# A change to a kernel

A Trainium2 kernel in raw Bass. Each change is traced through the code before it is run; then its result is given, and at the end why.

## The inputs

From the reference program:

~~~python
kernel_name = 'mk_seq_preln_d1_jaxref_r4_d938a2'
_drawn_inputs = setup_inputs
def setup_inputs(seed: int=0):
    np.random.seed(seed)
    _w = jnp.asarray
    def _L0_attn_setup():
        import jax, jax.numpy as jnp
        import numpy as np
        H = 1024
        D = H // 4
        key = jax.random.key(seed)
        k1, k2, k3, k4, k5 = jax.random.split(key, 5)
        x = jax.random.normal(k1, (4, 1024, H), dtype=jnp.float32)
        s_in = 1.0 / np.sqrt(H)
        Wqkv = jax.random.normal(k2, (H, 3 * D), dtype=jnp.float32) * s_in
        bqkv = jax.random.normal(k3, (3 * D,), dtype=jnp.float32) * 0.01
        Wo = jax.random.normal(k4, (D, H), dtype=jnp.float32) * (1.0 / np.sqrt(D))
        bo = jax.random.normal(k5, (H,), dtype=jnp.float32) * 0.01
        return {'x': x, 'Wqkv': Wqkv, 'bqkv': bqkv, 'Wo': Wo, 'bo': bo}
    _L0_attn_in = _L0_attn_setup()
    def _L0_ffn_setup():
        import jax, jax.numpy as jnp
        import numpy as np
        HID, INT, LAT, NE, K = (1024, 2048, 512, 8, 2)
        LN_EPS = 1e-05
        def _layernorm(x, gamma, beta):
            mu = jnp.mean(x, axis=-1, keepdims=True)
            var = jnp.var(x, axis=-1, keepdims=True)
            return (x - mu) * jax.lax.rsqrt(var + LN_EPS) * gamma + beta
        key = jax.random.key(seed)
        ks = jax.random.split(key, 8)
        s = lambda d: 1.0 / np.sqrt(d)
        return {'hidden_states': jax.random.normal(ks[0], (4, 512, HID), jnp.float32), 'gate_w': jax.random.normal(ks[1], (HID, NE), jnp.float32) * s(HID), 'up_w': jax.random.normal(ks[2], (HID, INT), jnp.float32) * s(HID), 'down_w': jax.random.normal(ks[3], (INT, HID), jnp.float32) * s(INT), 'fc1_w': jax.random.normal(ks[4], (HID, LAT), jnp.float32) * s(HID), 'fc2_w': jax.random.normal(ks[5], (LAT, HID), jnp.float32) * s(LAT), 'expert_w': jax.random.normal(ks[6], (LAT, LAT), jnp.float32), 'ln_gamma': jnp.ones((HID,), jnp.float32), 'ln_beta': jnp.zeros((HID,), jnp.float32)}
    _L0_ffn_in = _L0_ffn_setup()
    _d = {'L0_attn_x': _L0_attn_in['x'], 'L0_attn_Wqkv': _L0_attn_in['Wqkv'], 'L0_attn_bqkv': _L0_attn_in['bqkv'], 'L0_attn_Wo': _L0_attn_in['Wo'], 'L0_attn_bo': _L0_attn_in['bo'], 'L0_ffn_gate_w': _L0_ffn_in['gate_w'], 'L0_ffn_up_w': _L0_ffn_in['up_w'], 'L0_ffn_down_w': _L0_ffn_in['down_w'], 'L0_ffn_fc1_w': _L0_ffn_in['fc1_w'], 'L0_ffn_fc2_w': _L0_ffn_in['fc2_w'], 'L0_ffn_expert_w': _L0_ffn_in['expert_w'], 'L0_ffn_ln_gamma': _L0_ffn_in['ln_gamma'], 'L0_ffn_ln_beta': _L0_ffn_in['ln_beta']}
    _x0 = _d['L0_attn_x']
    _d['L0_attn_x'] = jax.random.normal(jax.random.fold_in(jax.random.key(seed), 1), (2, 2048, 1024), dtype=_x0.dtype)
    del _x0
    return _d
def setup_inputs(seed=0):
    import zlib
    import numpy as np
    out = dict(_drawn_inputs(seed))
    spreads = {'L0_ffn_ln_gamma': (1.0, 0.2), 'L0_ffn_ln_beta': (0.0, 0.1)}
    factors = {'L0_attn_bqkv': 4.043, 'L0_attn_bo': 5.323}
    for name, (base, spread) in spreads.items():
        noise = np.random.default_rng([zlib.crc32(name.encode()), seed]).standard_normal(out[name].shape)
        drawn = base * np.exp(spread * noise) if base else spread * noise
        out[name] = jnp.asarray(drawn.astype(out[name].dtype))
    for name, factor in factors.items():
        out[name] = (out[name] * factor).astype(out[name].dtype)
    return out
~~~

## The kernel

This version passes the check below. Parts that the changes do not touch are left out, as marked.

~~~python
import concourse.bass as bass
from concourse import mybir
from contextlib import ExitStack
F32 = mybir.dt.float32
F16 = mybir.dt.float16
BF16 = mybir.dt.bfloat16
U32 = mybir.dt.uint32
ALU = mybir.AluOpType
ACT = mybir.ActivationFunctionType
AX = mybir.AxisListType
RMAX = bass.bass_isa.ReduceOp.max
HI, LO = 0, 1
PRODUCTS = ((HI, HI), (HI, LO), (LO, HI))
P = 128
BANK = 512
# ... lines 16 to 37 left out
class Steps:
    def __init__(self, eng, sem):
        self.eng, self.sem, self.base, self.n = eng, sem, 0, 0
    def done(self, instruction):
        instruction.then_inc(self.sem, 1)
        self.n += 1
    def wait(self):
        self.eng.wait_ge(self.sem, self.base + self.n)
    def hold(self, held):
        held(self.sem, self.base + self.n)
# ... lines 48 to 55 left out
    last = None
# ... lines 57 to 89 left out
KB = 1024
AT = dict(
# ... lines 92 to 105 left out
BANK_QK, BANK_V = 0, 4
BANK_S, BANK_O, BANK_Y = 0, 4, 5
BANKS_F, BANKS_U, BANK_G, BANKS_R = (7, 0), (0, 1, 2, 3), 7, (7, 0, 1, 2, 3, 4, 5, 6)
def attention_inputs(nc, ctx, dm, dram, keep):
    TOK, S, H, D, TB, TILES = (dm[n] for n in ("TOK", "S", "H", "D", "TB", "TILES"))
    KC = H // P
    NBLK = TOK // TB
    NQK = 2 * D // P
    assert NQK == TILES and H == 2 * BANK and NBLK % 2 == 0 and NBLK >= 4
    place, scales, consts, graw, amall = (keep[n] for n in ("place", "scales", "consts", "graw", "amall"))
    sb = lambda n, s, d: ctx.enter_context(nc.sbuf_tensor("a_" + n, s, d))
    sem = lambda n: ctx.enter_context(nc.semaphore("a_" + n))
# ... lines 118 to 150 left out
    part = sb("part", [P, 8], F32)
# ... lines 152 to 158 left out
    bank, pV = keep["bank"], keep["psum"][:, BANK_V:BANK_V + TILES, 0:D]
    bias_in, gate_in = sem("bias_in"), sem("gate_in")
    wraw_in = [sem(f"wraw_in{n}") for n in range(4)]
    x_in = [sem(f"x_in{t}") for t in range(TILES)]
# ... lines 163 to 166 left out
    normed, hn_hi, hn_ready = sem("normed"), sem("hn_hi"), sem("hn_ready")
# ... lines 168 to 191 left out
    def sync_program(sync):
        hold = Holder(sync, held_sp)
        for t in range(2):
            sync.dma_start(x[:, t, :], x_d[0, t]).then_inc(x_in[t], 16)
# ... lines 196 to 206 left out
        def send_block(b, u, last):
# ... lines 208 to 210 left out
            for t in range(TILES):
                send_tile(b, u, t)
                if not last:
                    sync.dma_start(x[:, t, :], x_tile(b + 1, t)).then_inc(x_in[t], 16)
        def send_first():
            for t in range(2):
                send_tile(0, 0, t)
            for t in range(2, TILES):
                sync.dma_start(x[:, t, :], x_d[0, t]).then_inc(x_in[t], 16)
            for t in range(2):
                sync.dma_start(x[:, t, :], x_d[1, t]).then_inc(x_in[t], 16)
            sync.dma_start(graw[:], dram["gate_w"].rearrange("(c p) n -> p c n", p=P)).then_inc(gate_in, 16)
            for t in range(2, TILES):
                send_tile(0, 0, t)
                sync.dma_start(x[:, t, :], x_d[1, t]).then_inc(x_in[t], 16)
# ... lines 226 to 232 left out
    def pool_program(pool):
        def lo_tile(b, t):
            pool.wait_ge(hn_hi, TILES * b + t + 1)
            pool.tensor_tensor(hn[:, t % 2, LO, :], x[:, t, :], hn[:, t % 2, HI, :], ALU.subtract
                               ).then_inc(hn_ready, 1)
        for t in range(2):
            lo_tile(0, t)
        pool.wait_ge(hn_ready, TILES)
# ... lines 241 to 245 left out
    def act_program(act):
# ... lines 247 to 274 left out
        for c in range(2, 4):
            act.wait_ge(wraw_in[c], 16)
            nc.scalar.activation(wsq[:, w_chunk(c), :], wraw[:, w_chunk(c), :], ACT.Square, scale=0.5,
                                 accum_out=part[:, c:c + 1]).then_inc(w_squared, 1)
# ... lines 279 to 317 left out
    def evac_v_block(dve, steps, b):
        dve.wait_ge(v_ready, TILES * b + TILES)
        dve.scalar_tensor_tensor(v32, pV, 2.0 ** -QKV_SHIFT,
                                 brow.rearrange("p (a n) -> p a n", a=1).to_broadcast([P, TILES, D]),
                                 ALU.mult, ALU.add).then_inc(v_free, 1)
# ... lines 323 to 350 left out
    def pe_last(pe, t):
        if t == 0:
            pe.wait_ge(v_free, NBLK)
        v_tiles(pe, NBLK - 1, 1, ((0, 1), (2,), (3,))[t])
    def dve_program(dve):
        steps = Steps(dve, dve_steps)
        hold = Holder(dve, held_dve)
# ... lines 358 to 361 left out
        def norm_stats(b, t):
            m = mv[:, t % 2, :]
            dve.wait_ge(x_in[t], 16 * (b + 1))
# ... lines 365 to 367 left out
            dve.bn_aggr(m, stats[:]).then_inc(var_ready, 1)
# ... lines 369 to 390 left out
        dve.tensor_copy(part16[:, 0:1], part[:, 6:7]).then_inc(bound_part, 1)
# ... lines 392 to 405 left out
        def rows_lo(t):
            dve.wait_ge(hn_hi, t + 1)
            dve.tensor_tensor(hn[:, t % 2, LO, :], x[:, t, :], hn[:, t % 2, HI, :], ALU.subtract).then_inc(hn_ready, 1)
# ... lines 409 to 415 left out
        dve.wait_ge(hn_ready, 2)
# ... lines 417 to 461 left out
    def pe_program(pe):
        def first_block():
# ... lines 464 to 473 left out
            for half in range(2):
                tiles = range(2 * half, 2 * half + 2)
                cols = slice(2 * half * P, (2 * half + 2) * P)
# ... lines 477 to 499 left out
                for c in range(NQK):
                    products(nc, bank(BANK_QK + c)[:, cols], lambda a, k: wq[:, a, k, c * P:(c + 1) * P],
                             lambda a, k: hT[:, 0, a, k, cols], KC).then_inc(qk_ready, 1)
        def block_body(b, u, last=False):
            halves = 2 if b == 1 else 1
            for half in range(halves):
                for t in range(TILES * half // halves, TILES * (half + 1) // halves):
                    pe.wait_ge(hT_in[u][t], 32 * (b // 2 + 1))
                cols = slice(TB * half // halves, TB * (half + 1) // halves)
                for c in range(NQK):
                    if half == 0:
                        pe.wait_ge(qk_free, 2 * (NQK * b + c + 1))
                    mm = products(nc, bank(BANK_QK + c)[:, cols], lambda a, k: wq[:, a, k, c * P:(c + 1) * P],
                                  lambda a, k: hT[:, u, a, k, cols], KC)
                    if half == halves - 1:
                        mm.then_inc(qk_ready, 1)
# ... lines 516 to 532 left out
def attention(nc, ctx, dm, dram, keep, inputs, mix):
    TOK, S, H, D, NE = (dm[n] for n in ("TOK", "S", "H", "D", "NE"))
# ... lines 535 to 538 left out
    HALVES = H // BANK
# ... lines 540 to 545 left out
    place, scales, consts, graw, gate, amall = (keep[n] for n in ("place", "scales", "consts", "graw", "gate", "amall"))
    sb = lambda n, s, d: ctx.enter_context(nc.sbuf_tensor("b_" + n, s, d))
    sem = lambda n: ctx.enter_context(nc.semaphore("b_" + n))
# ... lines 549 to 577 left out
    bank = keep["bank"]
# ... lines 579 to 585 left out
    x_in = [sem(f"x_in{n}") for n in range(4)]
# ... lines 587 to 593 left out
    x1_d = dram["x1"].rearrange("(g t p) h -> g t p h", t=2, p=P)
# ... lines 595 to 610 left out
    def sync_program(sync):
        hold = Holder(sync, held_sp)
        for n in range(4):
            sync.sem_inc(x1_out[n], 16)
        def step(s):
# ... lines 616 to 623 left out
            for n in (r - 1,) if s < SCORES - 1 else (r - 1, r) if s == SCORES - 1 else (r,):
                if n >= 0:
                    hold(x1_ready, n + 1)
                    sync.dma_start(tile(x1_d, n // 2, n % 2), xr[:, n % 4, :]).then_inc(x1_out[n % 4], 16)
            if 0 <= v < SCORES:
                hold(x1_out[v % 4], 16 * (v // 4 + 1))
                sync.dma_start(xr[:, v % 4, :], tile(x_d, v // 2, v % 2)).then_inc(x_in[v % 4], 16)
# ... lines 631 to 714 left out
    def dve_program(dve):
        steps = Steps(dve, dve_steps)
        dve.sem_inc(p_free, 1)
        dve.sem_inc(o_split, 1)
        dve.sem_inc(y_free, HALVES)
# ... lines 720 to 773 left out
        def add_bias(r):
            row = xr[:, r % 4, :]
            if r == 0:
                dve.wait_ge(bo_in, 16)
            dve.wait_ge(y_free, HALVES * (r + 2))
            dve.tensor_tensor(row, row, bo, ALU.add).then_inc(x1_ready, 1)
        def step(s):
# ... lines 781 to 813 left out
            if r >= 0:
                dve.wait_ge(x_in[r % 4], 16 * (r // 4 + 1))
                for h in range(HALVES):
                    half = xr[:, r % 4, h * BANK:(h + 1) * BANK]
                    dve.wait_ge(y_ready, HALVES * r + h + 1)
                    dve.scalar_tensor_tensor(half, bank(BANK_Y + h), consts[:, C_Y:C_Y + 1], half,
                                             ALU.mult, ALU.add).then_inc(y_free, 1)
# ... lines 821 to 830 left out
    def pe_program(pe):
# ... lines 832 to 835 left out
        def step(s):
# ... lines 837 to 839 left out
            if s < SCORES:
                batch = g // PER_BATCH
                for j in range(SB):
# ... lines 843 to 845 left out
                    products(nc, bank(BANK_S + j),
                             lambda a, c: scores_of(0, a, c, batch, (g % PER_BATCH) * R + t * P, P),
                             lambda a, c: scores_of(1, a, c, batch, j * BANK, BANK), DC).then_inc(s_ready, 1)
                if s < 3:
                    inputs.pe_last(pe, s)
            if r >= 0:
# ... lines 852 to 854 left out
                for h in range(HALVES):
                    pe.wait_ge(y_free, HALVES * r + h + 1)
                    products(nc, bank(BANK_Y + h), lambda a, c: OT[:, p % 2, a, c, r % 2 * P:(r % 2 + 1) * P],
                             lambda a, c: wo[:, a, c, h * BANK:(h + 1) * BANK], DC).then_inc(y_ready, 1)
# ... lines 859 to 876 left out
def mixture(nc, ctx, dm, dram, keep):
    TOK, S, H, TB, TILES, INT, LAT, NE = (dm[n] for n in ("TOK", "S", "H", "TB", "TILES", "INT", "LAT", "NE"))
    KC, JU, JL, LC = H // P, INT // P, LAT // P, LAT // P
    NBLK, HALVES = TOK // TB, H // BANK
    PAIRS = TOK // (2 * P)
    FUSED = LC * HALVES
    CP, LP = JU // 2, JL // 2
    UP = CP + LP
    HT, HALF = TILES // 2, TB // 2
    RING = len(RING_AT)
# ... lines 887 to 889 left out
    per_m = lambda i: chunks(i) // 2
# ... lines 891 to 893 left out
    U_SLOTS = PER_U * UP
    slots = lambda i: U_SLOTS + 7 * per_m(i)
    KH = KC // 2
    assert HALVES == 2 and TILES == 4 and NE == 8 and JL == 4 and KH * P == BANK
    place, consts, scales, gate, bank, psum = (keep[n] for n in ("place", "consts", "scales", "gate", "bank", "psum"))
# ... lines 899 to 901 left out
    sb = lambda n, s, d: ctx.enter_context(nc.sbuf_tensor("c_" + n, s, d))
    sem = lambda n: ctx.enter_context(nc.semaphore("c_" + n))
# ... lines 904 to 906 left out
    OWN, SUM = 3, 4
    M1, M2, M6, M7, M5, M3, M4 = range(7)
    LEFT = {M1: A11 - 1, M2: A12 - 1, M3: OWN + S4, M4: A22 - 1, M5: OWN + S1, M6: OWN + S2, M7: OWN + S3}
    RIGHT = {M1: B11, M2: B21, M3: B22, M4: T4, M5: T1, M6: T2, M7: T3}
# ... lines 911 to 913 left out
    U_LOADS = (slice(V11, Z2 + 1, Z2 - V11), slice(V12, Z3 + 1, Z3 - V12), slice(Z1, Z1 + 1), slice(V22, Z4 + 1, Z4 - V22))
    U_PRODUCTS = (((G11, 0), (Y2, 1)), ((G21, 0), (Y3, 1)), ((Y1, 0),), ((Y4, 1), (G22, 0)))
    ring = [place(at, [2 * 2 * BANK], F16) for at in RING_AT]
    w1 = [w.rearrange("p (h a k n) -> p h a k n", h=2, a=2, n=P) for w in ring]
    w2 = [w.rearrange("p (h a n) -> p h a n", h=2, a=2) for w in ring]
    pairs = [place(at, [2, 2, BANK], F32) for at in PAIRS_AT]
    units = [place(at, [2, 2, BANK], F16) for at in UNITS_AT]
# ... lines 921 to 924 left out
    rS = [rS_up[:, c] for c in range(CP)] + [rS_lat[:, c] for c in range(LP)]
    rP = place(AT["c_rS"], [CP, 2, 4, HALF], F16)
    lat = place(AT["c_lat"], [JL, 2, TB], F16)
    wlat = place(AT["c_wlat"], [LC, HALVES, 2, BANK], F16)
    wlat_row = [place(AT["c_wlat"] + 4 * KB * c, [2 * H], F16) for c in range(LC)]
    route_row = place(AT["c_route"], [TB], F32)
    acc = place(AT["c_acc"], [TILES, H], F32)
# ... lines 932 to 935 left out
    eT = place(AT["c_eT"], [2, LC, LAT], F16)
    c2 = place(AT["c_c2"], [LC, 2, H], F16)
    m32 = place(AT["c_m32"], [2, BANK], F32)
    x0 = place(AT["c_x0"], [2, H], F32)
    hn0 = place(AT["c_hn0"], [2, 2, H], F16)
# ... lines 941 to 946 stand in the diff
    g16 = sb("g16", [P, G_ROWS, 2 * NE], F32)
    lg = sb("lg", [P, G_ROWS, NE], F32)
    top = sb("top", [P, TILES, 8], F32)
    route = sb("route", [P, TILES], F32)
    rsum = sb("rsum", [P, TILES], F32)
    stats = sb("stats", [P, 2, 6], F32)
# ... lines 953 to 965 stand in the diff
    u_half = lambda p, q: u_bank(p, q).rearrange("p (c n) -> p c n", c=2)
    pG = bank(BANK_G)[:, 0:G_ROWS * 2 * NE].rearrange("p (t e) -> p t e", t=G_ROWS)
    gate_rows = lambda i: TILES if first_turn(i) else G_ROWS
    e_in, c2_in, gb_in = sem("e_in"), sem("c2_in"), sem("gb_in")
    pair_in = [sem(f"pair_in{s}") for s in range(len(PAIRS_AT))]
# ... lines 971 to 973 left out
    bank_done, acc_copied = sem("bank_done"), sem("acc_copied")
    slot_moved = [sem(f"slot_moved{s}") for s in range(RING)]
    x_in = [sem(f"x_in{s}") for s in range(2)]
    hT_in = [sem(f"hT_in{t}") for t in range(TILES)]
    hS_in = sem("hS_in")
    xres_in = [sem(f"xres_in{s}") for s in range(2)]
    xres_summed = sem("xres_summed")
    out_sent = [sem(f"out_sent{t}") for t in range(TILES)]
    var_ready, std_ready, normed, hn_hi, hn_ready = (sem(n) for n in (
        "var_ready", "std_ready", "normed", "hn_hi", "hn_ready"))
    yvar_ready, ystd_ready, out_ready = sem("yvar_ready"), sem("ystd_ready"), sem("out_ready")
    f_ready, f_free, f_split = sem("f_ready"), sem("f_free"), sem("f_split")
    slot_used, u_free, u_two, u_added = sem("slot_used"), sem("u_free"), sem("u_two"), sem("u_added")
    squared, own_hi, own_lo, summed, sum_hi, sum_lo = (sem(n) for n in (
        "squared", "own_hi", "own_lo", "summed", "sum_hi", "sum_lo"))
    lat_split, m1_copied, d_added, rt_ready, rt_added, route_out, route_in = (sem(n) for n in (
        "lat_split", "m1_copied", "d_added", "rt_ready", "rt_added", "route_out", "route_in"))
# ... lines 991 to 993 left out
    x1_d = dram["x1"].rearrange("(b t p) h -> b t p h", t=TILES, p=P)
# ... lines 995 to 1003 left out
    R_TILES = TILES * HALVES
# ... lines 1005 to 1010 left out
    assert len(STAGE_OF) == FIRST_PAIRS and len(UNIT_OF) == 2 * FIRST_PAIRS
# ... lines 1012 to 1018 left out
    earlier = lambda table, n: [k for k in range(n) if table[k] == table[n]]
# ... lines 1020 to 1024 left out
    r_order = lambda i: D0_LAST if i == 0 else (2, 3, 0, 1)
    R_EARLY = 2
    PARTS = (OWN, SUM, OWN, SUM)
    d_slot = lambda i, m, q: U_SLOTS + m * per_m(i) + q
    use_of = lambda i, n: n if first_turn(i) else FIRST_SLOTS + through(i, slots(1), slots(MERGED)) + n
    used_up_to = lambda i, n: use_of(i, n) + 1
# ... lines 1031 to 1036 left out
    added_by = lambda i: through(i, 7, 9)
    halves_done = lambda i: R_TILES - 1 + through(i, 0, 2)
    slot_of = lambda i, n: use_of(i, n) % RING
# ... lines 1040 to 1075 left out
    def split_hi(act, n):
        p = n // 2
        act.wait_ge(pair_in[STAGE_OF[p]], 32 * (len(earlier(STAGE_OF, p)) + 1))
        if n >= RING:
            act.wait_ge(slot_used, n - RING + 1)
# ... lines 1081 to 1111 left out
    def load_slot(sync, i, n):
# ... lines 1113 to 1118 left out
        else:
            m, q = (n - U_SLOTS) // per_m(i), (n - U_SLOTS) % per_m(i)
            sync.dma_start(ring[s].rearrange("p (c n) -> p c n", c=2), ws_2[RIGHT[m], :, 2 * q:2 * q + 2, :]
                           ).then_inc(slot_moved[s], 16)
    def send(sync, hold, b, r):
        at, n, q = OWN * (r % 2), PARTS[r], r // 2
        for a, ready in ((HI, hn_hi), (LO, hn_ready)):
# ... lines 1126 to 1129 left out
    def sync_before(sync):
        for t in range(2):
            sync.dma_start(x0[:, t, :], x1_d[0, t]).then_inc(x_in[t], 16)
    def sync_ahead(sync, n):
        hold = Holder(sync, held_sp)
        if n < TILES:
            for a, ready in ((HI, hn_hi), (LO, hn_ready)):
                hold(ready, n + 1)
                sync.dma_start_transpose(hT[:, a, :, n * P:(n + 1) * P], hn0[:, n % 2, a, :]).then_inc(hT_in[n], 16)
        if n < 2:
            sync.dma_start(x0[:, n, :], x1_d[0, n + 2]).then_inc(x_in[n], 16)
# ... lines 1141 to 1153 left out
        hold = Holder(sync, held_sp)
# ... lines 1155 to 1160 left out
    def sync_program(sync):
        hold = Holder(sync, held_sp)
        for v, n in ((gamma, "ln_gamma"), (beta, "ln_beta")):
            sync.dma_start(v, dram[n].rearrange("(a n) -> a n", a=1).to_broadcast([P, H])).then_inc(gb_in, 16)
        for t in range(TILES):
            sync.sem_inc(out_sent[t], 16)
# ... lines 1167 to 1172 stand in the diff
            sync.dma_start(out_d[i, t], acc[:, t, :]).then_inc(out_sent[t], 16)
        def rows(b, q):
            for s in range(2):
                sync.dma_start(x[:, 2 * s:2 * s + 2, :].rearrange("p h n -> p (h n)"), x1_d[b, ORDER[2 * q + s]]
                               ).then_inc(x_in[s], 16)
# ... lines 1178 to 1182 left out
        def refill(i, n):
            hold(slot_used, used_up_to(i, n))
            if first_turn(i):
                hold(slot_moved[slot_of(i, n)], moved_up_to(i, n))
# ... lines 1187 to 1189 left out
            elif i < NBLK - 1:
                load_slot(sync, i + 1, ahead - end)
        def first_body():
            rows(1, 0)
            for p in range(FIRST_PAIRS):
# ... lines 1195 to 1207 left out
                if p == PARTS_AT[0]:
                    hold(slot_used, PLAIN_TILES)
# ... lines 1210 to 1213 left out
                if p == FIRST_PAIRS - 1:
                    for s in range(UNIT_SEMS):
                        hold(unit_out[s], units_out(s, 2 * IN_TIME))
                    for u in range(2):
                        residual(0, u)
# ... lines 1219 to 1230 left out
            for q in range(2):
                residual(0, 2 + q)
                store(0, q)
        def body(i, last):
            if not last:
                hold(hn_ready, TILES * i + TILES)
                rows(i + 1, 0)
            for n in range(slots(i)):
# ... lines 1239 to 1256 left out
                        hold(unit_out[s], units_out(s, ALL_UNITS) + 16)
                first = d_slot(i, M1, per_m(i))
                if n in (first, first + 2):
                    residual(i, (n - first) // 2)
                if not merged(i) and n in (slots(i) - 3, slots(i) - 1):
# ... lines 1262 to 1270 stand in the diff
                        send(sync, hold, i + 1, 0)
                    if n == first - 1:
                        send(sync, hold, i + 1, 1)
                        rows(i + 1, 1)
                    if n in (d_slot(i, M7, 1), d_slot(i, M5, 1)):
                        send(sync, hold, i + 1, 2 if n == d_slot(i, M7, 1) else 3)
        first_body()
        for i in range(1, NBLK):
            body(i, i == NBLK - 1)
        store(NBLK - 1, 2)
        t = r_order(NBLK - 1)[TILES - 1]
        for h, cols in enumerate((cols2, cols1)):
            hold(out_ready, TILES * NBLK + 2 + h)
            sync.dma_start(out_d[NBLK - 1, t][:, cols], acc[:, t, cols]).then_inc(out_sent[t], 16)
        for n in range(TILES):
            hold(out_sent[n], 16 * (NBLK + 1 + (n == t)))
    def pool_program(pool):
        def differences(b, q):
            at = differences_from(b) + SUM * q
            pool.wait_ge(hn_ready, TILES * b + 2 * q + 1)
# ... lines 1291 to 1296 left out
        def pair_sums(p):
# ... lines 1298 to 1300 left out
            if p < UP:
                pool.tensor_tensor(x1, x0, x1, ALU.add).then_inc(pair_summed, 1)
# ... lines 1303 to 1314 left out
        def latent_sums(q):
# ... lines 1316 to 1320 left out
            for u in range(2):
                part = wlat[:, q + LP * u]
                pool.tensor_tensor(w[:, u], part[:, :, HI, :], part[:, :, LO, :], ALU.add).then_inc(pair_summed, 1)
# ... lines 1324 to 1338 left out
        def body(i, last):
# ... lines 1340 to 1343 left out
            def sums_of(c, half):
                r, s = r32[:, c % 2], s32[c % 2]
                if half == 0:
                    pool.wait_ge(squared, owned(i) + c + 1)
                    pool.wait_ge(sum_lo, summed_parts(i) + c + 1)
                    pool.tensor_tensor(s[:, S1], r[:, A21], r[:, A22], ALU.add).then_inc(summed, 1)
# ... lines 1350 to 1355 left out
            for p in range(UP):
# ... lines 1357 to 1360 left out
                pool.tensor_tensor(r[:, 1], r[:, 1], r[:, 0], ALU.add).then_inc(u_two, 1)
# ... lines 1362 to 1365 left out
                    sums_of(UP - 1, half)
            if not last:
                for q in range(2):
                    differences(i + 1, q)
                    if i == 1:
                        latent_sums(q)
# ... lines 1372 to 1379 stand in the diff
        act.wait_ge(var_ready, n + 1)
        nc.scalar.activation(std[:], mv[:, 1:2], ACT.Sqrt, bias=epsc[:, 0:1], scale=2.0 ** (-2 * FF_SHIFT)
                             ).then_inc(std_ready, 1)
    def act_mid(act, n, t):
        if n < TILES and t == 0:
            sqrt_tile(act, n)
# ... lines 1386 to 1397 left out
    def act_program(act):
# ... lines 1399 to 1403 left out
        def part(b, r):
# ... lines 1405 to 1422 left out
        def out_std(i):
            for t in range(TILES):
                act.wait_ge(yvar_ready, TILES * i + t + 1)
                nc.scalar.activation(ystd[:], ymv[:, 1:2], ACT.Sqrt, bias=epsc[:, 1:2],
                                     scale=consts[:, C_SQUARE:C_SQUARE + 1]).then_inc(ystd_ready, 1)
        def first_body():
            gate_logits(0)
            for p in range(FIRST_PAIRS):
                if p < CP:
                    act.wait_ge(own_lo, p + 1)
                for u in range(2):
                    n = 2 * p + u
                    if p < CP:
                        act.wait_ge(slot_used, n + 1)
                        nc.scalar.activation(p32[:, p % 2].rearrange("p (u h) n -> p u (h n)", u=2)[:, u],
                                             bank(BANKS_U[n % 4]), ACT.Relu, scale=2.0 ** -UP_SHIFT).then_inc(u_free, 1)
                    elif p < UP:
                        act.wait_ge(slot_used, n + 1)
# ... lines 1441 to 1467 left out
            for n in range(R_TILES):
                t, h = D0_LAST[n // HALVES], n % HALVES
                if n < R_TILES - 1:
                    act.wait_ge(bank_done, n + 1)
                else:
                    act.wait_ge(slot_used, FIRST_SLOTS)
# ... lines 1474 to 1477 left out
        def body(i, last):
            def own_parts(c):
# ... lines 1480 to 1484 left out
                nc.scalar.activation(rS[c][:, HI, 0:OWN, :], r32[:, c % 2, 4 - OWN:, :], ACT.Copy).then_inc(own_hi, 1)
            def sum_parts(c):
                act.wait_ge(summed, sums_done(i) + 4 * c + 4)
                nc.scalar.activation(rS[c][:, HI, OWN:, :], s32[c % 2], ACT.Copy).then_inc(sum_hi, 1)
            def copy_first(p):
# ... lines 1490 to 1502 left out
                act.wait_ge(slot_used, used_up_to(i, PER_U * p))
# ... lines 1504 to 1539 left out
            act.wait_ge(slot_used, used_up_to(i, d_slot(i, M1, per_m(i)) - 1))
            for t in range(HT, TILES):
                act.wait_ge(out_sent[t], 16 * (i + 1))
            nc.scalar.activation(c12, product_banks(M1), ACT.Copy).then_inc(m1_copied, 1)
# ... lines 1544 to 1557 left out
    NORM, NORM_S, ROUTE, OUT = 4, 3, 2 + TILES + 1, 5
    BEFORE = 2
    def norm_stats(dve, steps, wait, rows):
# ... lines 1561 to 1564 left out
        dve.bn_aggr(mv[:], stats[:]).then_inc(var_ready, 1)
    def norm_rows(dve, steps, t):
# ... lines 1567 to 1574 left out
        dve.tensor_tensor(hn0[:, s, LO, :], x0[:, s, :], hn0[:, s, HI, :], ALU.subtract).then_inc(hn_ready, 1)
    def dve_before(dve):
        steps = Steps(dve, dve_steps)
# ... lines 1578 to 1587 left out
        steps = Steps(dve, dve_steps)
# ... lines 1589 to 1595 left out
    def dve_fuse(dve, start, end):
        steps = Steps(dve, dve_steps)
# ... lines 1598 to 1606 left out
        assert steps.n == end - start
    def dve_route(dve, steps, i):
        hold = Holder(dve, held_dve)
        dve.wait_ge(g_free, i + 2)
        if first_turn(i):
            for t in range(0, TILES, HT):
                at = slice(t, t + HT)
                steps.done(dve.tensor_tensor(lg[:, at], g16[:, at, 0:NE], g16[:, at, NE:2 * NE], ALU.add))
        else:
            steps.link(dve.tensor_tensor(lg[:], g16[:, :, 0:NE], g16[:, :, NE:2 * NE], ALU.add))
            halves = lg[:, 0:TILES].rearrange("p (h u) e -> p h u e", h=2)
            shared = lg[:, TILES:].rearrange("p (h u) e -> p h u e", h=1).to_broadcast([P, 2, HT, NE])
            steps.done(dve.tensor_tensor(halves, halves, shared, ALU.add))
        steps.hold(hold)
        for t in range(TILES):
            steps.done(dve.max(top[:, t, :], lg[:, t, :]))
        steps.wait()
        steps.link(dve.tensor_tensor(rsum[:], top[:, :, 0:1].rearrange("p t a -> p (t a)"),
                                     top[:, :, 1:2].rearrange("p t a -> p (t a)"), ALU.add))
        shift = ROUTE_SHIFT if merged(i) else ROUTE_SHIFT + ROUTED_LAT_SHIFT - LAT_SHIFT
        dve.tensor_scalar(route[:], rsum[:], 2.0 ** -shift, None, ALU.mult).then_inc(route_ready, 1)
    def dve_program(dve):
        steps = Steps(dve, dve_steps)
# ... lines 1630 to 1634 left out
        PER_BLOCK = ROUTE + TILES * (NORM_S + OUT)
        def next_stats(i, s):
            steps.at(start + i * PER_BLOCK + NORM_S * s + (ROUTE if s >= 2 or merged(i) else 0))
            norm_stats(dve, steps, (x_in[s % 2], 16 * (2 * (i + 1) + s // 2 + 1)),
# ... lines 1639 to 1644 left out
            dve.tensor_scalar(rows, rows, mv[:, 0:1], rstd[:], ALU.subtract, ALU.mult).then_inc(normed, 1)
        def next_part(i, r):
            n = PARTS[r]
            dve.wait_ge(hn_hi, TILES * (i + 1) + r + 1)
            dve.tensor_tensor(hn[:, LO, 0:n], x[:, 4 - n:], hn[:, HI, 0:n], ALU.subtract).then_inc(hn_ready, 1)
        def routing(i, last):
# ... lines 1651 to 1661 stand in the diff
                        dve.wait_ge(acc_copied, n + 1)
                    if not merged(i):
                        dve.wait_ge(rt_ready, R_TILES * i + n + 1)
                        dve.scalar_tensor_tensor(part, bank(BANKS_R[n]), route[:, t:t + 1], part, ALU.mult, ALU.add
                                                 ).then_inc(rt_added, 1)
# ... lines 1667 to 1673 stand in the diff
                dve.wait_ge(ystd_ready, TILES * i + q + 1)
                steps.link(dve.reciprocal(yrstd[:], ystd[:]))
# ... lines 1676 to 1688 stand in the diff
        def first_body():
            for p in range(FIRST_PAIRS):
                for u in range(2):
                    n = 2 * p + u
                    if CP <= p < UP:
# ... lines 1694 to 1722 left out
            routed(0, False, range(1))
            next_part(0, 3)
            routed(0, False, range(1, TILES))
        def body(i, last):
            def own_parts(c):
                dve.wait_ge(own_hi, owned(i) + c + 1)
                dve.tensor_tensor(rS[c][:, LO, 0:OWN, :], r32[:, c % 2, 4 - OWN:, :], rS[c][:, HI, 0:OWN, :], ALU.subtract
                                  ).then_inc(own_lo, 1)
            def sum_parts(c):
                dve.wait_ge(sum_hi, summed_parts(i) + c + 1)
                dve.tensor_tensor(rS[c][:, LO, OWN:, :], s32[c % 2], rS[c][:, HI, OWN:, :], ALU.subtract
# ... lines 1734 to 1740 left out
            for p in range(UP):
# ... lines 1742 to 1750 left out
                dve.wait_ge(slot_used, used_up_to(i, PER_U * p + 1))
# ... lines 1752 to 1754 left out
                dve.wait_ge(slot_used, used_up_to(i, PER_U * p + 2))
                dve.scalar_tensor_tensor(r[:, 0:2], u_half(p, 2)[:, 0:1].to_broadcast([P, 2, HALF]), 2.0 ** -shift, odd,
                                         ALU.mult, ALU.add).then_inc(u_added, 1)
# ... lines 1758 to 1760 left out
                dve.wait_ge(slot_used, used_up_to(i, PER_U * p + 3))
                dve.scalar_tensor_tensor(ends, u_half(p, 3), 2.0 ** -shift, ends, ALU.mult, ALU.add).then_inc(u_added, 1)
# ... lines 1763 to 1794 left out
            def product(m):
                dve.wait_ge(slot_used, used_up_to(i, d_slot(i, m, per_m(i)) - 1))
                return product_banks(m)
            dve.wait_ge(m1_copied, i)
            dve.tensor_tensor(c11, c12, product(M2), ALU.add).then_inc(d_added, 1)
# ... lines 1800 to 1804 left out
            dve.tensor_tensor(c12, c12, product(M6), ALU.add).then_inc(d_added, 1)
# ... lines 1806 to 1810 left out
            added = added_by(i)
            dve.wait_ge(d_added, added + 2)
            for t in range(HT):
                dve.wait_ge(out_sent[t], 16 * (i + 1))
            dve.tensor_tensor(c21, c12, product(M7), ALU.add).then_inc(d_added, 1)
            dve.wait_ge(d_added, added + 3)
            dve.tensor_tensor(c22, c21, product(M5), ALU.add).then_inc(d_added, 1)
            dve.tensor_tensor(c12, c12, product_banks(M5), ALU.add).then_inc(d_added, 1)
            if i == 1:
                for k in range(2 * LAT_PAIRS[1], 2 * LAT_PAIRS[1] + 2):
                    latent_unit_lo(dve, k)
            dve.wait_ge(d_added, added + 5)
            if merged(i):
                for m, first_tile, cols, op in ((M3, HT, cols2, ALU.add), (M4, 0, cols1, ALU.subtract)):
# ... lines 1825 to 1830 stand in the diff
                        else:
                            source = product(m)
                        part = acc[:, first_tile + u, cols]
# ... lines 1834 to 1839 stand in the diff
            routed(i, last, range(R_EARLY))
            dve.tensor_tensor(c21, c21, product(M4), ALU.subtract).then_inc(d_added, 1)
            dve.wait_ge(d_added, added + 7)
            routed(i, last, range(R_EARLY, TILES))
        first_body()
        turns(body)
    def pe_fuse(pe, start, end, scores_read):
        pe.wait_ge(e_in, 16 * 2 * LC)
        pe.wait_ge(c2_in, 16)
        for m in range(start, end):
            c, h = m // HALVES, slice(m % HALVES * BANK, (m % HALVES + 1) * BANK)
# ... lines 1851 to 1855 left out
    def pe_gate(pe, i):
# ... lines 1857 to 1861 left out
        else:
            pe.wait_ge(hS_in, 32 * TILES * i)
            if merged(i - 1):
                pe.wait_ge(d_added, added_by(i - 1) + 3)
            else:
                pe.wait_ge(rt_added, R_TILES * i + 1)
        def rows_of(n):
            if first_turn(i):
                return [(k, lambda a, k=k: hT[:, a, k, n * P:(n + 1) * P]) for k in range(KC)]
            kind, cols = n // HT, slice(n % HT * P, (n % HT + 1) * P)
            parts = (((Y1, 0), (G22, KH)), ((G21, KH),), ((G11, 0),))[kind]
            return [(k + at, lambda a, s=s, k=k: hS[:, a, s, k, cols]) for s, at in parts for k in range(KH)]
        for t in range(gate_rows(i)):
            rows = rows_of(t)
            for n, (k, lhs) in enumerate(rows):
                nc.tensor.matmul(pG[:, t, :], lhs(HI), gate[:, k, :], start=(n == 0), stop=False)
                mm = nc.tensor.matmul(pG[:, t, 0:NE], lhs(LO), gate[:, k, 0:NE], start=False, stop=(n == len(rows) - 1))
        mm.then_inc(g_ready, 1)
    def pe_program(pe):
        pe.wait_ge(f_split, 2 + FUSED)
        def routed_tiles(i, tiles=range(TILES)):
            pe.wait_ge(lat_split, 2 + JL + LP * i)
            for n in range(HALVES * tiles[0], HALVES * (tiles[-1] + 1)):
                t, h = r_order(i)[n // HALVES], n % HALVES
                if first_turn(i):
                    pe.wait_ge(acc_copied, min(n + 2, R_TILES))
                else:
                    pe.wait_ge(d_added, added_by(i) + (5, 6, 7, 3)[BANKS_R[n] // HALVES])
                products(nc, bank(BANKS_R[n]), lambda a, k: lat[:, k, a, t * P:(t + 1) * P],
                         lambda a, k: wlat[:, k, h, a, :], JL).then_inc(rt_ready, 1)
        def first_body():
            for n in range(PLAIN_TILES):
# ... lines 1894 to 1896 left out
                products(nc, bank(BANKS_U[n % 4]), lambda a, k: w1[n % RING][:, k // KH, a, k % KH, :],
                         lambda a, k: hT[:, a, k, :], KC).then_inc(slot_used, 1)
            pe.wait_ge(own_lo, CP + 2)
            pe.wait_ge(g_free, 2)
            for j in range(JU):
                pe.wait_ge(part_lo, PLAIN_TILES + j + 1)
                for t in (D0_LAST if j == JU - 1 else (2, 3, 0, 1)):
                    if j == 0 and t == 0:
                        pe.wait_ge(u_free, FIRST_FREED)
                    for h in range(HALVES):
                        for k, (a, b) in enumerate(PRODUCTS):
                            mm = nc.tensor.matmul(
                                bank(HALVES * t + h), rP[:, j // 2, a, 2 * (j % 2) + t // HT, t % HT * P:(t % HT + 1) * P],
                                w2[(PLAIN_TILES + j) % RING][:, h, b, :], start=(j == 0 and k == 0),
                                stop=(j == JU - 1 and k == len(PRODUCTS) - 1))
                        if j == JU - 1 and (t, h) != (D0_LAST[-1], HALVES - 1):
                            mm.then_inc(bank_done, 1)
                mm.then_inc(slot_used, 1)
            routed_tiles(0)
            pe_gate(pe, 1)
        def body(i, last):
            def weights(n):
                pe.wait_ge(slot_moved[slot_of(i, n)], moved_up_to(i, n))
            for p in range(UP):
                if p < 2:
                    if merged(i - 1):
                        pe.wait_ge(d_added, added_by(i - 1) + (7, 9)[p])
# ... lines 1924 to 1929 left out
                for q in range(PER_U):
                    n = PER_U * p + q
                    weights(n)
                    w = ring[slot_of(i, n)].rearrange("p (m a k n) -> p m a k n", m=2, a=2, n=P)
                    for m, (g, col) in enumerate(U_PRODUCTS[q]):
                        mm = products(nc, u_half(p, q)[:, col], lambda a, k: w[:, m, a, k, :],
                                      lambda a, k: hS[:, a, g, k, :], KH)
                    mm.then_inc(slot_used, 1)
# ... lines 1938 to 1940 left out
            for m in range(7):
                if m == M4 and not merged(i):
                    routed_tiles(i, range(R_EARLY))
                if m == M6 and merged(i):
                    pe.wait_ge(sum_lo, 2 + summed_parts(i) + UP)
                if m < 4:
                    pe.wait_ge(u_added, ADDS * (UP * (i - 1) + CP + 1 + m // 2))
                elif m == 4:
# ... lines 1949 to 1963 stand in the diff
                    for q in range(per_m(i)):
# ... lines 1965 to 1972 stand in the diff
                        product(q, 0)
                        product(q, 1).then_inc(slot_used, 1)
            if not merged(i):
                routed_tiles(i, range(R_EARLY, TILES))
            if not last:
                pe_gate(pe, i + 1)
        first_body()
        for i in range(1, NBLK):
            body(i, i == NBLK - 1)
# ... lines 1982 to 1987 left out
def program(nc, x, Wqkv, bqkv, Wo, bo, gate_w, up_w, down_w, fc1_w, fc2_w, expert_w, ln_gamma, ln_beta, out):
    B, S, H = x.shape
    D, INT, LAT, NE = Wo.shape[0], up_w.shape[1], fc1_w.shape[1], gate_w.shape[1]
    TOK = B * S
    dm = dict(TOK=TOK, S=S, H=H, D=D, INT=INT, LAT=LAT, NE=NE, TB=BANK, TILES=BANK // P)
    dram = dict(
# ... lines 1994 to 1996 left out
        x1=nc.dram_tensor("x1", [TOK, H], F32).ap(),
        ws_in=nc.dram_tensor("ws_in", [(INT + LAT) // (2 * P), P, 7 * H], F16).ap(),
        ws_out=nc.dram_tensor("ws_out", [(INT + LAT) // (2 * P), P, 7 * H], F16).ap(),
        route=nc.dram_tensor("route", [TOK // BANK, BANK], F32).ap(),
# ... lines 2001 to 2003 left out
    with ExitStack() as ctx:
        sb = lambda n, s, d: ctx.enter_context(nc.sbuf_tensor(n, s, d))
        sem = lambda n: ctx.enter_context(nc.semaphore(n))
        arena = sb("arena", [P, Arena.SIZE // 4], F32)
        place = Arena(arena)
        psum = ctx.enter_context(nc.psum_tensor("psum", [P, 8, BANK], F32))
# ... lines 2010 to 2061 left out
~~~

## The check

Each version is built for the chip and then run in the instruction-level simulator with its race detector on. The run must end, and the outputs must be finite and agree with the reference within bounds. A version can fail by a data race, a semaphore race, a deadlock, NaN or inf, wrong values, a read of memory that it has not written, or a refusal by the build. The simulator fills memory that was never written with NaN and refuses most reads of bytes that still belong to an earlier tile. The race detector takes semaphore waits and drains, with what follows from them, as order. Queue order serves between TensorE's matmuls and transposes, except in the row-tile case below; on another engine it does not order a compute instruction's write after an earlier compute instruction's read, whatever the distance. It also counts as data races, when nothing orders them, two engines on one PSUM bank and 32-partition quadrant, reads included; two matmuls from different row tiles of one tiling mode into one bank and quadrant; and two Pool instructions in which different Q7 cores both read or both write the same 16 partitions, the cores being counted from each operand's start partition. A wait on an engine's compute instruction covers its earlier compute instructions. Most reads of SBUF or PSUM bytes last written under another tensor's name are refused, padding included.

## Change 1, to the kernel above

~~~diff
--- before.py
+++ after.py
@@ -941,6 +941,7 @@
     x = place(AT["c_x"], [4, BANK], F32)
     hn = place(AT["c_hn"], [2, SUM, BANK], F16)
     xres = [place(at, [H], F32) for at in AT["c_xres"]]
+    xres_last = xres + [place(AT["c_x"] + 4 * KB * s, [H], F32) for s in range(2)]
     gamma = place(AT["c_gamma"], [H], F32)
     beta = place(AT["c_beta"], [H], F32)
     G_ROWS = 3 * HT
@@ -953,13 +954,14 @@
     mv = sb("mv", [P, 2], F32)
     std = sb("std", [P, 1], F32)
     rstd = sb("rstd", [P, 1], F32)
-    ystats = sb("ystats", [P, 2, 6], F32)
+    ystats = sb("ystats", [P, 3, 6], F32)
     ymv = sb("ymv", [P, 2], F32)
     ystd = sb("ystd", [P, 1], F32)
     yrstd = sb("yrstd", [P, 1], F32)
     epsc = sb("epsc", [P, 2], F32)
     first, second = slice(0, HT), slice(HT, TILES)
     cols2, cols1 = slice(0, BANK), slice(BANK, H)
+    LAST_COLS = (slice(0, 3 * P), slice(3 * P, BANK))
     c11, c12, c21, c22 = (acc[:, second, cols1], acc[:, second, cols2], acc[:, first, cols1], acc[:, first, cols2])
     product_banks = lambda m: psum[:, HT * (m % 4):HT * (m % 4) + HT, :]
     u_bank = lambda p, q: bank(PER_U * (p % 2) + q)
@@ -1167,6 +1169,9 @@
         def residual(i, q):
             hold(out_ready, TILES * i + q + 1)
             sync.dma_start(xres[q % 2], x1_d[i, r_order(i)[q]]).then_inc(xres_in[q % 2], 16)
+        def residual_last(s):
+            hold(hn_ready, TILES * NBLK)
+            sync.dma_start(xres_last[HT + s], x1_d[NBLK - 1, r_order(NBLK - 1)[HT + s]]).then_inc(x_in[s], 16)
         def store(i, q):
             t = r_order(i)[q]
             hold(out_ready, TILES * i + q + 3)
@@ -1262,9 +1267,12 @@
                     q = (n - slots(i) + 3) // 2
                     residual(i, 2 + q)
                     store(i, q)
+                if last and n in (first + 1, first + 3):
+                    residual_last((n - first) // 2)
                 if merged(i) and n == d_slot(i, M4, 0) - 1:
                     for q in range(2):
-                        residual(i, 2 + q)
+                        if not last:
+                            residual(i, 2 + q)
                         store(i, q)
                 if not last:
                     if n == U_SLOTS - 1:
@@ -1372,8 +1380,11 @@
                 return
             pool.wait_ge(gb_in, 32)
             for q in range(TILES):
-                pool.wait_ge(xres_in[q % 2], 16 * (2 * i + q // 2 + 1))
-                pool.tensor_tensor(xres[q % 2], xres[q % 2], beta, ALU.add).then_inc(xres_summed, 1)
+                if q < HT:
+                    pool.wait_ge(xres_in[q], 16 * (2 * i + 1))
+                else:
+                    pool.wait_ge(x_in[q - HT], 16 * (2 * NBLK + 1))
+                pool.tensor_tensor(xres_last[q], xres_last[q], beta, ALU.add).then_inc(xres_summed, 1)
         first_body()
         turns(body)
     def sqrt_tile(act, n):
@@ -1651,11 +1662,11 @@
             steps.at(start + i * PER_BLOCK + (0 if merged(i) else 2 * NORM_S))
             dve_route(dve, steps, i)
             assert steps.n == ROUTE
-        def routed(i, last, tiles=range(TILES), halves=(), done=0):
+        def routed(i, last, tiles=range(TILES), halves=range(HALVES), done=0):
             steps.at(start + i * PER_BLOCK + ROUTE + (-tiles[0] if last else NORM_S * TILES) + OUT * tiles[0] + done)
             for q in tiles:
                 t = r_order(i)[q]
-                for h in halves or range(HALVES):
+                for h in halves:
                     n = HALVES * q + h
                     part = acc[:, t, h * BANK:(h + 1) * BANK]
                     if first_turn(i):
@@ -1667,7 +1678,7 @@
                         dve.wait_ge(rt_added, R_TILES * (i + 1) + n + 1)
                     steps.done(dve.bn_stats(ystats[:, h, :], part))
                 steps.hold(Holder(dve, held_dve))
-                dve.bn_aggr(ymv[:], ystats[:]).then_inc(yvar_ready, 1)
+                dve.bn_aggr(ymv[:], ystats[:, 0:done if done > HALVES else HALVES]).then_inc(yvar_ready, 1)
                 row = acc[:, t, :]
                 dve.wait_ge(yvar_ready, TILES * i + q + 1)
                 steps.link(dve.scalar_tensor_tensor(row, row, ymv[:, 0:1], gamma, ALU.subtract, ALU.mult))
@@ -1676,13 +1687,13 @@
                 if last:
                     dve.wait_ge(xres_summed, q + 1)
                     for cols in (cols2, cols1) if q == TILES - 1 else (slice(0, H),):
-                        dve.scalar_tensor_tensor(row[:, cols], row[:, cols], yrstd[:], xres[q % 2][:, cols], ALU.mult, ALU.add
+                        dve.scalar_tensor_tensor(row[:, cols], row[:, cols], yrstd[:], xres_last[q][:, cols], ALU.mult, ALU.add
                                                  ).then_inc(out_ready, 1)
                     continue
                 steps.link(dve.scalar_tensor_tensor(row, row, yrstd[:], beta, ALU.mult, ALU.add))
                 dve.wait_ge(xres_in[q % 2], 16 * (2 * i + q // 2 + 1))
                 dve.tensor_tensor(row, row, xres[q % 2], ALU.add).then_inc(out_ready, 1)
-            assert steps.n == OUT * len(tiles) - done - (len(tiles) if last else 0)
+            assert steps.n == OUT * len(tiles) - min(done, HALVES) - (len(tiles) if last else 0)
         def early_stats(i, last, q, h):
             steps.at(start + i * PER_BLOCK + ROUTE + (-q if last else NORM_S * TILES) + OUT * q)
             steps.done(dve.bn_stats(ystats[:, h, :], acc[:, r_order(i)[q], h * BANK:(h + 1) * BANK]))
@@ -1825,6 +1836,8 @@
                     for u in range(HT):
                         n, h = HT * (m - M3) + u, m - M3
                         early_stats(i, last, n, 1 - h)
+                        if last and n == TILES - 1:
+                            break
                         if u == 0:
                             dve.wait_ge(bank_done, halves_done(i) + m - M3 + 1)
                             source = product_banks(m)
@@ -1834,6 +1847,17 @@
                         dve.tensor_tensor(part, part, source[:, u], op).then_inc(d_added, 1)
                         dve.wait_ge(d_added, added + 6 + n)
                         routed(i, last, range(n, n + 1), halves=(h,), done=1)
+                if last:
+                    for k, cols in enumerate(LAST_COLS):
+                        part, source = acc[:, HT - 1, BANK:H][:, cols], product_banks(M4)[:, 1, cols]
+                        if k == 0:
+                            dve.wait_ge(bank_done, halves_done(i) + 3)
+                        else:
+                            source = product(M4)[:, 1, cols]
+                        dve.tensor_tensor(part, part, source, ALU.subtract).then_inc(d_added, 1)
+                        dve.wait_ge(d_added, added + 5 + TILES + k)
+                        steps.done(dve.bn_stats(ystats[:, 1 + k, :], part))
+                    routed(i, last, range(TILES - 1, TILES), halves=(), done=3)
                 return
             dve.tensor_tensor(c12, c12, product(M3), ALU.add).then_inc(d_added, 1)
             dve.wait_ge(d_added, added + 6)
@@ -1949,15 +1973,15 @@
                     pe.wait_ge(m1_copied, i)
                 else:
                     pe.wait_ge(d_added, added_by(i) + m - 4)
-                def product(q, u):
+                def product(q, u, cols=slice(0, BANK)):
                     for cc in range(2):
                         c = 2 * q + cc
                         if m == M1 and u == 0 and c >= CP:
                             pe.wait_ge(own_lo, 2 + owned(i) + c + 1)
                         for k, (a, b) in enumerate(PRODUCTS):
                             mm = nc.tensor.matmul(
-                                product_banks(m)[:, u, :], rS[c][:, a, LEFT[m], u * P:(u + 1) * P],
-                                w2[slot_of(i, d_slot(i, m, q))][:, cc, b, :], start=(c == 0 and k == 0),
+                                product_banks(m)[:, u, cols], rS[c][:, a, LEFT[m], u * P:(u + 1) * P],
+                                w2[slot_of(i, d_slot(i, m, q))][:, cc, b, cols], start=(c == 0 and k == 0),
                                 stop=(c == chunks(i) - 1 and k == len(PRODUCTS) - 1))
                     return mm
                 if merged(i) and m in (M3, M4):
@@ -1965,8 +1989,12 @@
                         weights(d_slot(i, m, q))
                         mm = product(q, 0)
                     mm.then_inc(bank_done, 1)
+                    if last and m == M4:
+                        for q in range(per_m(i)):
+                            mm = product(q, 1, LAST_COLS[0])
+                        mm.then_inc(bank_done, 1)
                     for q in range(per_m(i)):
-                        product(q, 1).then_inc(slot_used, 1)
+                        product(q, 1, LAST_COLS[1] if last and m == M4 else slice(0, BANK)).then_inc(slot_used, 1)
                 else:
                     for q in range(per_m(i)):
                         weights(d_slot(i, m, q))
~~~

### Trace

1. The hunks in order.
- `xres_last` is four [H] F32 rows: the two `xres` rows, then two at `AT["c_x"] + 4 KB * s`, over `x`.
- `ystats` grows from [P,2,6] to [P,3,6]. `LAST_COLS` splits a bank into columns 0:384 and 384:512.
- Sync: `residual_last(s)` loads into c_x on `x_in[s]` at slots first+1 and first+3. In the last turn the old `residual(i, 2 + q)` is dropped.
- Pool: waits and targets per q use `xres_in` for q<2 and `x_in` for q≥2.
- DVE `routed`: new `halves` default, `bn_aggr` over `done` chunks, `xres_last[q]`, and a changed assert.
- DVE product loop: a break at the last row, then two column pieces of M4 on `bank_done`, `slot_used`, `d_added` and `dve_steps`.
- PE `product`: a `cols` argument. The last M4, u=1, is made in two passes, with an extra `bank_done` after the first.

2. Does the c_x reuse have room and order? `x` is [4,512] F32, 8 KB, and the two rows are 4 KB each, so they fill it exactly. All are views of `arena`, so the name is the same. `hold(hn_ready, TILES * NBLK)` needs all four parts of block NBLK-1. `next_part` reads `x` after waiting `hn_hi`, so ACT's read and Pool's differences of a part come before that part's increment. The printed readers of `x` are finished. The address table is left out, so any last-turn alias of c_x cannot be checked.

3. Does the `x_in[s]` count agree? Block 0 gives two increments (`sync_before` and `sync_ahead`). `rows(b, q)` gives two for each of blocks 1..NBLK-1. That is 2*NBLK increments, and `residual_last` makes 2*NBLK+1. Pool waits `16 * (2 * NBLK + 1)`. The DVE statistics waits reach at most 16*2*NBLK and precede the load through `hn_ready`. The values match and no two loads on one semaphore are in flight together.

4. `xres_in[q]` for q=0,1 in the last turn: each earlier block gives two increments, then one, so the level is 16*(2i+1), as Pool waits. Dropping the second load also removes the overwrite of `xres`. DVE waits `xres_summed` at q+1, and Pool issues q in order and increments on completion. Sync meets first+1 and first+3 well before the M4 stores, and its `hn_ready` hold is met in the previous turn, so there is no cycle here. GpSimd works on SBUF operands of equal partitions, which is legal.

5. DVE step counts. For n=3, `early_stats` does one step at base b, the two pieces do two more, and `routed(..., done=3)` restarts at b+3. `steps.hold` there covers all three. The remaining steps are the `gamma` link and the reciprocal link, 2. The assert gives 5 - min(3,2) - 1 = 2. For done=1 it is 5-1-1 = 3, which is one stat and two links. Both hold. Default callers now get range(2), as before.

6. Is `ystats` free to be rewritten? Row n=2 waited `yvar_ready` after its `bn_aggr`, so the new writes to entries 0, 1 and 2 follow that read. `ystats[:, 0:3]` is written in full: entry 0 by `early_stats` with h=0, entries 1 and 2 by the pieces. The chunks hold 512, 384 and 128 elements. Correctness needs the aggregation to weigh by the counts in the records; the Trainium skill does not say. This stays a small numerical risk.

7. `d_added` in the last turn: 5 before the loop, then n=0,1,2 give 8, and the pieces give 9 and 10. The waits are `added + 5 + TILES + k` = added+9 and added+10. These match. The gate of a next block does not exist here.

8. `bank_done`: `halves_done(i)` is the base. M3 u=0 gives +1, M4 u=0 gives +2, the M4 first piece gives +3. DVE waits +1, +2 and +3 in that order. The counts match, and PE matmuls complete in order, so the value +3 really covers columns 0:384 being finished.

9. Do the two PE passes damage each other's accumulation? The first pass begins with start=True on columns 0:384, runs all chunks and closes. The second begins with start=True on columns 384:512. The PSUM page says such a start clears the bits of the whole bank, not the data, and the first piece is no longer accumulating. The values are safe. All weights needed stay in their slots, since `slot_used` is raised only in the second pass.

10. Which bank do the pieces sit in, and who uses it? `M1, M2, M6, M7, M5, M3, M4 = range(7)` makes M4 = 6. `product_banks` gives psum banks 2*(6%4) = 4 to 5, so u=1 is bank 5, all 128 partitions. Both pieces are therefore in one 2 KB bank.
PE, in program order:
- `mm = product(q, 1, LAST_COLS[0])` for each q, then `mm.then_inc(bank_done, 1)`.
- immediately `product(q, 1, LAST_COLS[1] ...).then_inc(slot_used, 1)`, which writes bank 5 columns 384:512.

DVE, k=0: `dve.wait_ge(bank_done, halves_done(i) + 3)`, then `dve.tensor_tensor(part, part, source, ALU.subtract)` with source `product_banks(M4)[:, 1, cols]`, a read of bank 5 columns 0:384.

11. Can anything keep the second pass away from that read? Inside `product` the only wait is for `m == M1`. Between the `bank_done` increment and the second pass there is no wait, and nothing there waits for `d_added`. In the other direction, DVE for k=0 does not wait `slot_used`; only k=1 does, through `product(M4)`. So the second pass's matmul writes and the DVE read are unordered in both directions. The columns are disjoint, but the Trainium skill's PSUM page makes the bank and 32-partition quadrant the unit of collision, and says disjoint columns of one bank still collide. The check counts exactly this as a race.

12. Is the older half-by-half scheme similar? There M4 u=0 is bank 4 and u=1 is bank 5, so DVE reads bank 4 while PE writes bank 5: different banks, clean. The change moved the split inside one bank, and that is where the protection is lost.

13. Is the branch reached? The DVE code sits under `if merged(i)` with `if last`, and PE's under `merged(i) and m in (M3, M4)` with `last and m == M4`. The definition of `merged` is left out, but the unconditional `acc` path and Pool's count for the last turn assume that it holds. The 24 bytes of `ystats` growth is small.

14. Weighing. Forecast: the first fault is the PE write to bank 5, columns 384:512, against the DVE read of bank 5, columns 0:384, unordered on every schedule. The unequal-count aggregation is a lesser doubt and would show only in values later. The semaphore counts and the c_x reuse close. A data race by PSUM bank conflict is expected.

Verdict before the run: it fails with a data race (chance of passing: 4 in 100).

### Result

The version failed with a data race.

~~~text
PsumBankConflict: PSUM bank conflict (core 0): DVE READ(psum) and the earlier PE WRITE(psum) both use PSUM bank 5, partitions 0-31, and nothing orders them: the earlier instruction is PE instruction #14873 and engine DVE is only synchronized with PE instructions through #14851.
Prior Instruction I-26231 :  PE Matmult out=[dt.float32@psum_set+2944:[[4096, 128], [1, 128]]] in=[dt.float16@arena_set+23936:[[104448, 128], [1, 128]], dt.float16@arena_set+86656:[[104448, 128], [1, 128]]] start_tensor_calc=False stop_tensor_calc=False tile_size=(128, 128) tile_position=(0, 0) 
Current Instruction I-10162 : DVE TensorTensor wait:S[c_bank_done]>=20 out=[dt.float32@arena_set+28160:[[52224, 128], [1, 384]]] in=[dt.float32@arena_set+28160:[[52224, 128], [1, 384]], dt.float32@psum_set+2560:[[4096, 128], [1, 384]]] op=AluOpType.subtract  update:S[c_d_added]++1
~~~

## Trying a fix

Steps 10 and 11 found it: PE's write at `psum_set+2944` and DVE's read at `+2560`, after `c_bank_done>=20`, share bank 5. Waiting for that read would undo the overlap; the second piece instead needs another bank: bank 7, free once M7's addition brings `d_added` to `added_by(i) + 3`.

~~~diff
--- before.py
+++ after.py
@@ -1854,5 +1854,6 @@
                             dve.wait_ge(bank_done, halves_done(i) + 3)
                         else:
-                            source = product(M4)[:, 1, cols]
+                            product(M4)
+                            source = product_banks(M7)[:, 1, cols]
                         dve.tensor_tensor(part, part, source, ALU.subtract).then_inc(d_added, 1)
                         dve.wait_ge(d_added, added + 5 + TILES + k)
@@ -1974,5 +1975,5 @@
                 else:
                     pe.wait_ge(d_added, added_by(i) + m - 4)
-                def product(q, u, cols=slice(0, BANK)):
+                def product(q, u, cols=slice(0, BANK), at=m):
                     for cc in range(2):
                         c = 2 * q + cc
@@ -1981,5 +1982,5 @@
                         for k, (a, b) in enumerate(PRODUCTS):
                             mm = nc.tensor.matmul(
-                                product_banks(m)[:, u, cols], rS[c][:, a, LEFT[m], u * P:(u + 1) * P],
+                                product_banks(at)[:, u, cols], rS[c][:, a, LEFT[m], u * P:(u + 1) * P],
                                 w2[slot_of(i, d_slot(i, m, q))][:, cc, b, cols], start=(c == 0 and k == 0),
                                 stop=(c == chunks(i) - 1 and k == len(PRODUCTS) - 1))
@@ -1994,6 +1995,10 @@
                             mm = product(q, 1, LAST_COLS[0])
                         mm.then_inc(bank_done, 1)
+                        pe.wait_ge(d_added, added_by(i) + 3)
                     for q in range(per_m(i)):
-                        product(q, 1, LAST_COLS[1] if last and m == M4 else slice(0, BANK)).then_inc(slot_used, 1)
+                        if last and m == M4:
+                            product(q, 1, LAST_COLS[1], M7).then_inc(slot_used, 1)
+                        else:
+                            product(q, 1).then_inc(slot_used, 1)
                 else:
                     for q in range(per_m(i)):
~~~

The two pieces now lie in banks 5 and 7, so the read of columns 0:384 meets no PE write. The wait for `added_by(i) + 3` puts the reuse of bank 7 after DVE's only printed read of M7, and that addition needs nothing from M4. All semaphore counts stay as they were. The remaining doubts are the unequal-count `bn_aggr` and a left-out user of c_x; neither looks likely to fail. Chance of passing: 84 in 100.

The patched version passed the check.

The pass confirms that moving the second piece from bank 5 to bank 7 removes the conflict, and the outputs stay within bounds (the patched version was not run on a chip). It cures the fault. Both pieces and the early read are kept, so no part of the change is given up; the second pass only gains a wait for M7's addition.

## Why change 1 failed

The rule, from the Trainium skill's PSUM page and from the check, is that a collision is judged by bank and 32-partition quadrant, so disjoint columns do not help. Before the change, M4's `bank_done` increment in a merged turn released only a read of the u=0 half, in bank 4, while PE wrote the u=1 half, in bank 5, and that half was read only after `slot_used`.

A chip would be harmed when the accesses overlap: the page reports `PSUM_COLLISION` and mostly wrong data for the reader. That is not run for this kernel.

The trace in hindsight. The forecast was right, and steps 10 and 11 decided it. The patched version keeps the three-record `bn_aggr` with 512, 384 and 128 elements, and its outputs agree within bounds, so the doubt of step 6 did not show as a failure in the simulator. Its pass also supports the `x_in`, `xres_in`, `d_added` and c_x checks of steps 2 to 8. Step 2 rested partly on the left-out address table and on left-out ACT and Pool reads of `x`; step 13 inferred `merged` for the last turn, and the message shows that the branch is reached.

To carry over. When a PSUM result is split so that a reader can start on the first piece while TensorE computes the next, check that the pieces lie in different banks (or quadrants), or that a wait orders the read against the next writes, since disjoint columns of one bank and quadrant still collide. If the second piece moves to another bank, check the wait that frees that bank.
